# A change to a kernel

A Trainium2 kernel in raw Bass. Each change is traced through the code before it is run; then its result is given, and at the end why.

## The inputs

The reference program's inputs, by name, type and shape:

~~~text
x: float32 [8, 512, 512]
ctx_2048: float32 [8, 512, 1024]
mask_BxS2_fk1: float32 [8, 512]
L0_attn_pos: float32 [1023, 1, 512]
L0_attn_in_proj_weight: float32 [1536, 512]
L0_attn_in_proj_bias: float32 [1536]
L0_attn_pos_proj_weight: float32 [512, 512]
L0_attn_pos_proj_bias: float32 [512]
L0_attn_out_proj_weight: float32 [512, 512]
L0_attn_out_proj_bias: float32 [512]
L0_attn_r_w_bias: float32 [16, 32]
L0_attn_r_r_bias: float32 [16, 32]
L0_xattn_W_src: float32 [1024, 1024]
L0_xattn_b_src: float32 [1024]
L0_xattn_W_tgt: float32 [512, 512]
L0_xattn_b_tgt: float32 [512]
L0_xattn_W_out: float32 [512, 1024]
L0_xattn_b_out: float32 [512]
L0_ffn_w1: float32 [2048, 512]
L0_ffn_b1: float32 [2048]
L0_ffn_w2: float32 [512, 2048]
L0_ffn_b2: float32 [512]
~~~

## The kernel

This version passes the check below. Parts that the changes do not touch are left out, as marked.

~~~python
from contextlib import ExitStack
import concourse.bass as bass
from concourse import mybir
F32 = mybir.dt.float32
F16 = mybir.dt.float16
F8 = mybir.dt.float8e4
ALU = mybir.AluOpType
ACT = mybir.ActivationFunctionType
AX = mybir.AxisListType
P = 128
E = 512
KT = E // P
T = 8
B = 512
NB = B // P
H1, D1 = 16, 32
R = 16
C = 1024
CT = C // P
NBATCH = 8
H2, D2 = 8, 64
DV = D2 + 1
FF = 2048
FT = FF // P
WS = 64.0
EPS = 1e-5
NEG = -1e30
BQ, BO, BS, BG = 0, 3 * E, 4 * E, 4 * E + 2 * E
NROW = BG + H1 * R
def terms(a, b):
    return ((a[0], b[0]), (a[0], b[1]), (a[1], b[0]))
class Sems:
    def __init__(self, nc, ctx):
        self.nc, self.ctx = nc, ctx
    def __call__(self, name):
        return self.ctx.enter_context(self.nc.semaphore(name))
def wait_from(eng, sem, value):
    if not isinstance(value, int) or value > 0:
        eng.wait_ge(sem, value)
def all_stored(sp, w):
    for i in range(2):
        sp.wait_ge(w.st_out[i], 16 * 2 * 8 * NBATCH // 2)
    for i in range(3):
        sp.wait_ge(w.x1_out[i], 16 * len(range(i, NB * T, 3)))
def stand_alone(eng, sem):
    eng.sem_inc(sem, 1)
def layer_norm_factors(pool, w, mv, vs, out, done, at):
    pool.tensor_tensor(vs[:, :], mv[:, 1:2], w.consts[:, 1:2], ALU.add).then_inc(done, 1)
    pool.wait_ge(done, at + 1)
    pool.tensor_tensor(out[:, 0:1], vs[:, :], w.consts[:, 0:1], ALU.pow).then_inc(done, 1)
    pool.wait_ge(done, at + 2)
    pool.tensor_tensor(out[:, 2:3], mv[:, 0:1], out[:, 0:1], ALU.mult).then_inc(done, 1)
    pool.wait_ge(done, at + 3)
    pool.tensor_tensor(out[:, 1:2], w.consts[:, 2:3], out[:, 2:3], ALU.subtract).then_inc(done, 1)
def identity(nc, pool, ident, made):
    pool.memset(ident[:, :], 0.0).then_inc(made, 1)
    pool.wait_ge(made, 1)
    pool.affine_select(out=ident[:, :], in_=ident[:, :], compare_op=ALU.not_equal, fill=1.0, base=0,
                       pattern=[[-1, P]], channel_multiplier=1).then_inc(made, 1)
def scale_rows(act, raw, step):
    act.activation(raw, raw, ACT.Copy, scale=WS).then_inc(step, 1)
def negated_high_rows(dve, rows, raw, step):
    dve.tensor_scalar(rows, raw, -1.0, None, ALU.mult).then_inc(step, 1)
def split_rows(dve, rows, raw, ident, step):
    dve.scalar_tensor_tensor(out=rows, in0=rows, scalar=ident[0:2, 1:2], in1=raw, op0=ALU.mult,
                             op1=ALU.add).then_inc(step, 1)
def prepare_a(nc, ctx, d, w):
    sb = lambda name, shape, dt: ctx.enter_context(nc.sbuf_tensor(name, shape, dt))
# ... lines 69 to 79 left out
    trb = [ctx.enter_context(nc.psum_tensor(f"pa_tr{i}", [P, 512], F32)) for i in range(4)]
    posb = ctx.enter_context(nc.psum_tensor("pa_pos", [P, 512], F32))
    gb = [ctx.enter_context(nc.psum_tensor(f"pa_g{i}", [P, 512], F32)) for i in range(2)]
    g0b = ctx.enter_context(nc.psum_tensor("pa_gbias", [P, 512], F32))
# ... lines 84 to 93 left out
    POS_AT, G_AT = 12, 18
# ... lines 95 to 138 left out
        def _(pool):
            identity(nc, pool, w.ident, made)
            pool.memset(w.ones[:, :], 1.0).then_inc(made, 1)
            for i, c in enumerate((-0.5, EPS, 0.0, 1.0 / WS, 1.0 / WS)):
                pool.memset(w.consts[:, i:i + 1], c)
            pool.memset(pos_n[:, :], 0.0).then_inc(zeroed, 1)
            pool.memset(pb[:, :, :, :], 0.0).then_inc(zeroed, 1)
            pool.memset(w.rows[:, :], 0.0).then_inc(zeroed, 1)
# ... lines 147 to 159 left out
                mm.then_inc(pos_filled, 1)
            def position_weights():
                pe.wait_ge(pb_ready, 5)
                for e in range(KT):
                    for o in range(4):
                        mm = pe.matmul(gb[e // 2][:, (e % 2) * 256 + o * 64:(e % 2) * 256 + (o + 1) * 64],
                                       win_n[:, o, e * P:(e + 1) * P], pb[:, o, :, :].rearrange("p h r -> p (h r)"), start=True, stop=True)
                    if e % 2:
                        mm.then_inc(g_filled, 1)
                for o in range(4):
                    mm = pe.matmul(g0b[0:2, o * 64:(o + 1) * 64], bqr2[:, o, :],
                                   pb[:, o, :, :].rearrange("p h r -> p (h r)"), start=True, stop=True)
                mm.then_inc(g_filled, 1)
            pe.wait_ge(made, 2)
            seen = set()
            for n, (name, src, _, lo) in enumerate(jobs):
                if n == POS_AT:
                    projected_positions()
                if n == G_AT:
                    position_weights()
                if name not in seen:
                    pe.wait_ge(loaded[name], 16)
                    seen.add(name)
                if n >= 4:
                    pe.wait_ge(tr_lo, n - 3)
                for k in range(4):
                    mm = pe.transpose(trb[n % 4][:, k * P:(k + 1) * P], src[:, k * P:(k + 1) * P], w.ident[:, :])
                mm.then_inc(tr_filled, 1)
        @block.vector
        def _(dve):
            def biases_and_projected_positions():
                dve.wait_ge(loaded["small"], 16 * 12)
                dve.wait_ge(zeroed, 2)
                for q in range(2):
                    dve.tensor_tensor(bqr2[:, :, q], bcols[:, 1, :], bcols[:, 2, :], ALU.add).then_inc(step, 1)
                dve.tensor_tensor(raw[:, 0:E], raw[:, 0:E], rww[:, :], ALU.add).then_inc(step, 1)
                dve.wait_ge(pos_filled, 2)
                for q in range(4):
                    rows = slice(32 * q, 32 * q + 32)
                    dve.tensor_tensor(pb[rows, :, q, :], posb[rows, 256:256 + 4 * R].rearrange("p (o r) -> p o r", o=4),
                                      bcols[rows, 0, :].unsqueeze(2).to_broadcast([32, 4, R]),
                                      ALU.add).then_inc(pb_ready, 1)
                dve.wait_ge(step, 3)
                dve.sem_inc(pb_ready, 1)
            def position_weights():
                dve.wait_ge(g_filled, 3)
                dve.tensor_scalar(raw[:, BG:NROW], g0b[0:2, 0:256], WS, None, ALU.mult).then_inc(step, 1)
                for n in range(2):
                    dve.wait_ge(g_hi, n + 1)
                    dve.scalar_tensor_tensor(
                        out=w.gT[1][:, 2 * n:2 * n + 2, :, :].rearrange("p k h r -> p (k h r)"), in0=gb[n][:, :],
                        scalar=WS, in1=w.gT[0][:, 2 * n:2 * n + 2, :, :].rearrange("p k h r -> p (k h r)"),
                        op0=ALU.mult, op1=ALU.subtract).then_inc(g_lo, 1)
                dve.wait_ge(step, 6)
                negated_high_rows(dve, w.rows[0:2, BG:NROW], raw[:, BG:NROW], step)
                dve.wait_ge(step, 7)
                split_rows(dve, w.rows[0:2, BG:NROW], raw[:, BG:NROW], w.ident, step)
            for n, (name, _, hi, lo) in enumerate(jobs):
                if n == POS_AT:
                    biases_and_projected_positions()
                if n == POS_AT + 3:
                    dve.wait_ge(scaled, 1)
                    dve.wait_ge(zeroed, 3)
                    negated_high_rows(dve, w.rows[0:2, 0:BG], raw[:, 0:BG], step)
                if n == POS_AT + 5:
                    dve.wait_ge(step, 4)
                    split_rows(dve, w.rows[0:2, 0:BG], raw[:, 0:BG], w.ident, step)
                if n == G_AT:
                    position_weights()
                dve.wait_ge(tr_hi, n + 1)
                src = trb[n % 4][:, :].rearrange("p (k o) -> p k o", k=4)
                if lo is None:
                    dve.sem_inc(tr_lo, 1)
                else:
                    dve.scalar_tensor_tensor(out=lo, in0=src, scalar=WS, in1=hi, op0=ALU.mult,
                                             op1=ALU.subtract).then_inc(tr_lo, 1)
RING = 3
QUARTERS = 8 * NBATCH
class FirstHalf:
    STEPS = 16 * NB + 4
    SCORES_FIRST = (0, 0, 1, 1, 1, 1, 1, 1)
    SCORES = (1, 1, 2, 1, 2, 1, 2, 1)
    VALUES = (0, 1, 0, 1, 0, 1, 0, 1)
    VALUES_LAST = (1, 2, 1, 2, 2, 1, 2, 2)
    def __init__(self):
        counts = []
        for b in range(NB):
            counts += self.SCORES if b else self.SCORES_FIRST
            counts += self.VALUES if b < NB - 1 else self.VALUES_LAST
        at, self.by_step = 0, []
        for n in counts:
            self.by_step.append(list(range(at, at + n)))
            at += n
        assert at == QUARTERS, at
        self.first_uses = [("x", t) for t in range(T)] + [("c", n) for n in range(5)]
        order = list(self.first_uses)
        for g in range(self.STEPS):
            order += self.uses(g)
        self.use_no = {use: u for u, use in enumerate(order)}
        order = [("k", t) for t in range(T)] + [("q", 0)]
        for g in range(self.STEPS):
            order += self.projections(g)
        self.pj_no = {job: n for n, job in enumerate(order)}
    def quarters(self, g):
        return self.by_step[g] if 0 <= g < 16 * NB else []
    def tiles(self, g):
        return [8 * (g // 16) + g % 8] if 0 <= g < 16 * NB and g % 16 >= 8 else []
    def uses(self, g):
        b, t = g // 16, g % 8
        out = [("o", n) for n in self.tiles(g - 1)]
        if b < NB - 1 and (1 <= g % 16 <= 8):
            out.append(("x", 8 * (b + 1) + g % 16 - 1))
        return out + [("c", n + 5) for n in self.quarters(g) if n + 5 < QUARTERS]
    def turns(self, g):
        late = [use for use in self.uses(g - 1) if use[0] == "c"] if g else [("c", 4)]
        return late + [use for use in self.uses(g) if use[0] != "c"]
    def loads_after(self, g):
        return [use for use in self.uses(g + 1) if use[0] != "o"]
    def projections(self, g):
        b, t = g // 16, g % 8
        if g >= 16 * NB:
            return []
        if g % 16 < 8:
            out = [("v", 8 * b + t)]
            if b == 0:
                out += [("q", t + 1)] if t + 1 < T else []
                out.append(("p", t))
            return out
        return [(kind, 8 * (b + 1) + t) for kind in "qkp"] if b < NB - 1 else []
def phase_a(nc, ctx, d, w):
    sb = lambda name, shape, dt: ctx.enter_context(nc.sbuf_tensor(name, shape, dt))
    sem = Sems(nc, ctx)
    pair = lambda name, shape: [sb(f"{name}_{x}", shape, F16) for x in ("hi", "lo")]
    q, k = w.q, w.k
    v, prod = w.v, w.prod
    bd = sb("bd", [P, T, H1, T], F32)
    pr = sb("pr", [P, T, H1, T], F32)
    xT = pair("xT", [P, T, KT, P])
    xn, xn_ld = w.xn, w.xn_ld
    cn = [sb(f"cn{i}", [P, 512], F32) for i in range(2)]
    cT = [pair(f"cT{i}", [P, CT, 256]) for i in range(2)]
    rows16 = [pair(f"rows16_{i}", [P, 512]) for i in range(RING)]
    stage = [pair(f"stage{i}", [P, 512]) for i in range(2)]
    ctx1 = sb("ctx1", [P, E], F32)
    mx = ctx1[:, 0:T * H1]
    c1T = pair("c1T", [P, KT, P])
    x1 = [sb(f"x1_{i}", [P, E], F32) for i in range(3)]
    small = sb("small", [P, 42], F32)
    stats = [small[:, 6 * i:6 * i + 6] for i in range(3)]
    mv = [small[:, 18 + 2 * i:20 + 2 * i] for i in range(3)]
    rstd = [small[:, 24 + 3 * i:27 + 3 * i] for i in range(3)]
    mk = [small[:, 33 + 2 * i:35 + 2 * i] for i in range(2)]
    mks = [small[:, 37 + 2 * i:39 + 2 * i] for i in range(2)]
    vs = small[:, 41:42]
    bank = lambda name: ctx.enter_context(nc.psum_tensor(name, [P, 512], F32))
    pj_b = [bank(f"pj_b{i}") for i in range(3)]
    sm_b = [bank(f"sm_b{i}") for i in range(3)]
    om_b = [bank(f"om_b{i}") for i in range(2)]
    names = ("row_hi", "row_lo", "pj_filled", "pj_copied", "sm_filled", "sm_hi", "sm_lo", "om_filled", "om_used",
             "sc_prod", "sc_done", "av_prod", "av_half", "av_done", "probs", "exped", "ln_stats", "ln_mv", "ln_rstd",
             "ln_done", "mk_scaled")
    s = {n: sem("A_" + n) for n in names}
    turned = [sem(f"A_turned{i}") for i in range(RING)]
    res_ld = [sem(f"A_res_ld{i}") for i in range(3)]
    cn_ld, mk_ld = ([sem(f"A_{n}{i}") for i in range(2)] for n in ("cn_ld", "mk_ld"))
    ws_filled, ws_hi, ws_lo = (sem("A_ws_" + n) for n in ("filled", "hi", "lo"))
    st_out, x1_out = w.st_out, w.x1_out
    ctx_q = d.ctx.rearrange("b (hs st p) (kh k) -> b hs st p kh k", hs=2, st=2, kh=2)
    kt_out = w.kT_d.rearrange("b z (o p) s -> b z p o s", p=P)
    v_out = w.v_d.rearrange("b z (st p) o -> b z st p o", p=P)
    m_in = d.mask.rearrange("b (hs st p) -> b hs p st", hs=2, p=P)
    x_in = d.x.rearrange("t (nb p) e -> nb t p e", p=P)
    x1_o = w.x1_d.rearrange("t (nb p) e -> nb t p e", p=P)
    plan = FirstHalf()
    bank4 = lambda z: z[:, :].rearrange("p (j c) -> p j c", j=4)
    def ws_job(n):
        o, kk = n // 2, n % 2
        hi, lo = (z[:, 4 * kk:4 * kk + 4, o * P:(o + 1) * P] for z in w.wsT)
        return w.ws_n[o][:, kk * 512:(kk + 1) * 512], sm_b[n % 3], hi, lo
    def row_source(kind, i):
        return {"x": xn[i % 2], "c": cn[i % 2], "o": ctx1}[kind][:, :]
    def turned_into(kind, i, z):
        if kind == "x":
            return xT[z][:, i % T, :, :]
        if kind == "o":
            return c1T[z][:, :, :]
        return cT[(i // 4) % 2][z][:, 4 * (i % 2):4 * (i % 2) + 4, (i % 4) // 2 * P:((i % 4) // 2 + 1) * P]
    def wait_turned(pe, kind, i):
        u = plan.use_no[kind, i]
        pe.wait_ge(turned[u % RING], 32 * (u // RING + 1))
    with nc.Block() as block:
        @block.sync
        def _(sp):
            def load_rows(kind, i):
                if i >= 2:
                    sp.wait_ge(s["row_lo"], plan.use_no[kind, i - 2] + 1)
                if kind == "x":
                    sp.dma_start(xn[i % 2][:, :], x_in[i // T, i % T]).then_inc(xn_ld[i % 2], 16)
                else:
                    b, off = i // 8, i % 8
                    sp.dma_start(cn[i % 2][:, :], ctx_q[b, off // 4, (off % 4) // 2, :, off % 2, :]).then_inc(
                        cn_ld[i % 2], 16)
            def turn(kind, i):
                u = plan.use_no[kind, i]
                sp.wait_ge(s["row_lo"], u + 1)
                if kind == "x" and i >= T:
                    sp.wait_ge(s["pj_filled"], plan.pj_no["v", i - T] + 1)
                if kind == "o" and i:
                    sp.wait_ge(s["om_filled"], i)
                if kind == "c" and i >= 8:
                    sp.wait_ge(s["sm_filled"], 4 * (i // 4 - 1))
                for z in range(2):
                    sp.dma_start_transpose(turned_into(kind, i, z), rows16[u % RING][z][:, :]).then_inc(
                        turned[u % RING], 16)
            def load_mask(j):
                if j >= 2:
                    sp.wait_ge(s["mk_scaled"], j - 1)
                with nc.allow_non_contiguous_dma(reason="a mask as a column"):
                    sp.dma_start(mk[j % 2][:, :], m_in[j // 2, j % 2]).then_inc(mk_ld[j % 2], 16)
            def store_stage(n):
                sp.wait_ge(s["sm_lo"], n + 1)
                batch, hs, c = n // 8, (n % 8) // 4, n % 4
                for z in range(2):
                    if c < 2:
                        dst = kt_out[batch, z, :, 2 * c:2 * c + 2, hs * 256:(hs + 1) * 256]
                        src = stage[n % 2][z][:, :].rearrange("p (o s) -> p o s", o=2)
                    else:
                        dst = v_out[batch, z, 2 * hs + c - 2]
                        src = stage[n % 2][z][:, :]
                    sp.dma_start(dst, src).then_inc(st_out[n % 2], 16)
            def load_residual(n):
                if n >= 3:
                    sp.wait_ge(x1_out[n % 3], 16 * (n // 3))
                sp.dma_start(x1[n % 3][:, :], x_in[n // T, n % T]).then_inc(res_ld[n % 3], 16)
            def store_x1(n):
                sp.wait_ge(s["ln_done"], n + 1)
                sp.dma_start(x1_o[n // T, n % T], x1[n % 3][:, :]).then_inc(x1_out[n % 3], 16)
            load_mask(0)
            for i in range(2):
                load_rows("c", i)
            for kind, i in plan.first_uses:
                if kind == "x" or i < 4:
                    turn(kind, i)
                if (kind, i + 2) in plan.first_uses and (kind, i + 2) not in (("x", 0), ("x", 1)):
                    load_rows(kind, i + 2)
            for use in plan.loads_after(-1):
                load_rows(*use)
            for g in range(plan.STEPS):
                for n in plan.quarters(g - 1):
                    store_stage(n)
                for n in plan.tiles(g - 4):
                    store_x1(n)
                for use in plan.turns(g):
                    turn(*use)
                for use in plan.loads_after(g):
                    load_rows(*use)
                for n in plan.quarters(g):
                    if n % 4 == 2 and n + 2 < QUARTERS:
                        load_mask((n + 2) // 4)
                for n in plan.tiles(g - 1):
                    load_residual(n)
                if g == 16 * (NB - 1) + 8 and w.b_ld is not None:
                    sp.wait_ge(s["sc_done"], 8 * NB)
                    sp.dma_start(w.wt_n, d.tgt_w.rearrange("(o p) k -> p o k", p=P)).then_inc(w.b_ld["wt"], 16)
                    sp.dma_start(w.wx_n, d.xout_w.rearrange("(o p) k -> p o k", p=P)).then_inc(w.b_ld["wx"], 16)
                if g == 16 * (NB - 1) + 13 and w.b_ld is not None:
                    for n in range(0, NB * T, T):
                        sp.wait_ge(x1_out[n % 3], 16 * (n // 3 + 1))
                    sp.dma_start(w.x1n, w.x1_d.rearrange("b (tt p) e -> b p tt e", p=P)[0]).then_inc(w.x_ld, 16)
            if w.b_ld is None:
                all_stored(sp, w)
        @block.gpsimd
        def _(pool):
            def scale_mask(j):
                if j >= 2:
                    pool.wait_ge(s["sm_lo"], 4 * (j - 1))
                pool.wait_ge(mk_ld[j % 2], 16 * (j // 2 + 1))
                pool.tensor_tensor(mks[j % 2][:, :], mk[j % 2][:, :], w.consts[:, 3:5],
                                   ALU.mult).then_inc(s["mk_scaled"], 1)
            def row_lo(kind, i):
                u = plan.use_no[kind, i]
                hi, lo = rows16[u % RING]
                pool.wait_ge(s["row_hi"], u + 1)
                pool.tensor_tensor(lo[:, :], row_source(kind, i), hi[:, :], ALU.subtract).then_inc(s["row_lo"], 1)
            def norm_factors(n):
                pool.wait_ge(s["ln_mv"], n + 1)
                layer_norm_factors(pool, w, mv[n % 3], vs, rstd[n % 3], s["ln_rstd"], 4 * n)
            for use in plan.first_uses:
                row_lo(*use)
            scale_mask(0)
            for g in range(plan.STEPS):
                for n in plan.tiles(g - 3):
                    norm_factors(n)
                for use in plan.uses(g):
                    row_lo(*use)
                for n in plan.quarters(g):
                    if n % 4 == 2 and n + 2 < QUARTERS:
                        scale_mask((n + 2) // 4)
        @block.tensor
        def _(pe):
            def weight_transposes(n):
                src, bank, _, _ = ws_job(n)
                pe.wait_ge(w.ws_ld[n // 4], 32)
                if n >= 3:
                    pe.wait_ge(ws_lo, n - 2)
                for j in range(4):
                    mm = pe.transpose(bank[:, j * P:(j + 1) * P], src[:, j * P:(j + 1) * P], w.ident[:, :])
                mm.then_inc(ws_filled, 1)
            def projection(kind, i):
                t, n = i % T, plan.pj_no[kind, i]
                if kind == "p":
                    rel = slice(T - 1 - t, 2 * T - 1 - t)
                    rhs = [z[:, :, :, rel] for z in w.gT]
                    bias = w.rows[:, BG:NROW].rearrange("p (h r) -> p h r", h=H1)[:, :, rel]
                    out = pj_b[n % 3][:, 0:P].rearrange("p (h r) -> p h r", h=H1)
                else:
                    a = "qkv".index(kind)
                    rhs = [z[:, :, a * E:(a + 1) * E] for z in w.winT]
                    bias, out = w.rows[:, a * E:(a + 1) * E], pj_b[n % 3][:, :]
                wait_turned(pe, "x", i)
                if n >= 3:
                    pe.wait_ge(s["pj_copied"], n - 2)
                for j in range(KT):
                    for m, (a, c) in enumerate(terms([z[:, t, j, :] for z in xT], [z[:, j] for z in rhs])):
                        pe.matmul(out, a, c, start=(j == 0 and m == 0), stop=False)
                pe.matmul(out, w.ones[:, 0:P], bias, start=False, stop=True).then_inc(s["pj_filled"], 1)
            def output_projection(n):
                wait_turned(pe, "o", n)
                if n >= 2:
                    pe.wait_ge(s["om_used"], n - 1)
                out = om_b[n % 2][:, :]
                for j in range(KT):
                    for m, (a, c) in enumerate(terms([z[:, j, :] for z in c1T], [z[:, j, :] for z in w.woT])):
                        pe.matmul(out, a, c, start=(j == 0 and m == 0), stop=False)
                pe.matmul(out, w.ones[:, 0:P], w.rows[:, BO:BS], start=False, stop=True).then_inc(s["om_filled"], 1)
            def context_products(n):
                c, buf, out = n % 4, (n // 4) % 2, sm_b[n % 3]
                if n >= 3:
                    pe.wait_ge(s["sm_lo"], n - 2)
                if c == 0:
                    for i in range(4):
                        wait_turned(pe, "c", n + i)
                if c < 2:
                    for o in range(2):
                        rows = slice((2 * c + o) * P, (2 * c + o + 1) * P)
                        dst = out[:, o * 256:(o + 1) * 256]
                        for j in range(CT):
                            for m, (a, z) in enumerate(terms([z[:, j, rows] for z in w.wsT],
                                                             [z[:, j, :] for z in cT[buf]])):
                                pe.matmul(dst, a, z, start=(j == 0 and m == 0), stop=False)
                        mm = pe.matmul(dst, w.rows[:, BS + (2 * c + o) * P:BS + (2 * c + o + 1) * P],
                                       w.ones[:, 0:256], start=False, stop=True)
                else:
                    cols = slice((c - 2) * P, (c - 1) * P)
                    for j in range(CT):
                        for m, (a, z) in enumerate(terms([z[:, j, cols] for z in cT[buf]],
                                                         [z[:, j, E:2 * E] for z in w.wsT])):
                            pe.matmul(out[:, :], a, z, start=(j == 0 and m == 0), stop=False)
                    mm = pe.matmul(out[:, :], w.ones[:, 0:P], w.rows[:, BS + E:BS + 2 * E], start=False, stop=True)
                mm.then_inc(s["sm_filled"], 1)
            for t in range(T):
                weight_transposes(2 * t)
                weight_transposes(2 * t + 1)
                projection("k", t)
            projection("q", 0)
            pe.wait_ge(ws_lo, 16)
            for g in range(plan.STEPS):
                for n in plan.tiles(g - 2):
                    output_projection(n)
                for n in plan.quarters(g):
                    context_products(n)
                for kind, i in plan.projections(g):
                    projection(kind, i)
        @block.scalar
        def _(act):
            def row_hi(kind, i):
                u = plan.use_no[kind, i]
                if u >= RING:
                    act.wait_ge(turned[u % RING], 32 * (u // RING))
                if kind == "x":
                    act.wait_ge(xn_ld[i % 2], 16 * (i // 2 + 1))
                elif kind == "c":
                    act.wait_ge(cn_ld[i % 2], 16 * (i // 2 + 1))
                else:
                    act.wait_ge(s["av_done"], i + 1)
                act.activation(rows16[u % RING][0][:, :], row_source(kind, i), ACT.Copy).then_inc(s["row_hi"], 1)
            def copy_projection(kind, i):
                b, t, n = i // T, i % T, plan.pj_no[kind, i]
                if b:
                    if kind in "qk":
                        act.wait_ge(s["sc_done"], 8 * b)
                    elif kind == "p":
                        act.wait_ge(s["probs"], 6 * (b - 1) + 1)
                    else:
                        act.wait_ge(s["av_prod"], 8 * b)
                act.wait_ge(s["pj_filled"], n + 1)
                dst = {"q": q, "k": k, "v": v, "p": bd}[kind]
                src = pj_b[n % 3]
                src = src[:, 0:P].rearrange("p (h r) -> p h r", h=H1) if kind == "p" else src[:, :]
                act.activation(dst[:, t], src, ACT.Copy, scale=1.0 / WS).then_inc(s["pj_copied"], 1)
            def stage_hi(n):
                act.wait_ge(s["sm_filled"], n + 1)
                if n >= 2:
                    act.wait_ge(st_out[n % 2], 32 * (n // 2))
                scale = 1.0 / WS
                if n % 4 >= 2:
                    act.wait_ge(s["mk_scaled"], n // 4 + 1)
                    scale = mks[(n // 4) % 2][:, n % 4 - 2:n % 4 - 1]
                act.activation(stage[n % 2][0][:, :], sm_b[n % 3][:, :], ACT.Copy, scale=scale).then_inc(s["sm_hi"], 1)
            def normalize(n):
                act.wait_ge(s["ln_rstd"], 4 * n + 4)
                f = rstd[n % 3]
                act.activation(x1[n % 3][:, :], x1[n % 3][:, :], ACT.Identity, bias=f[:, 1:2],
                               scale=f[:, 0:1]).then_inc(s["ln_done"], 1)
            def exponentials(b):
                act.wait_ge(s["probs"], 6 * b + 3)
                act.activation(pr[:, :, :, :], pr[:, :, :, :], ACT.Exp, scale=D1 ** -0.5).then_inc(s["exped"], 1)
            def weights_hi(n):
                _, bank, hi, _ = ws_job(n)
                act.wait_ge(ws_filled, n + 1)
                act.activation(hi, bank4(bank), ACT.Copy, scale=WS).then_inc(ws_hi, 1)
            firsts = list(plan.first_uses)
            for use in firsts[:3]:
                row_hi(*use)
            for t in range(T):
                weights_hi(2 * t)
                weights_hi(2 * t + 1)
                for use in firsts[3 + t:4 + t]:
                    row_hi(*use)
                copy_projection("k", t)
            for use in firsts[3 + T:]:
                row_hi(*use)
            copy_projection("q", 0)
            for g in range(plan.STEPS):
                for use in plan.uses(g):
                    row_hi(*use)
                if g % 16 == 8 and g < 16 * NB:
                    exponentials(g // 16)
                for n in plan.quarters(g):
                    stage_hi(n)
                for kind, i in plan.projections(g):
                    copy_projection(kind, i)
                for n in plan.tiles(g - 3):
                    normalize(n)
        @block.vector
        def _(dve):
            def stage_lo(n):
                scale = mks[(n // 4) % 2][:, n % 4 - 2:n % 4 - 1] if n % 4 >= 2 else 1.0 / WS
                hi, lo = stage[n % 2]
                dve.wait_ge(s["sm_hi"], n + 1)
                dve.scalar_tensor_tensor(out=lo[:, :], in0=sm_b[n % 3][:, :], scalar=scale, in1=hi[:, :],
                                         op0=ALU.mult, op1=ALU.subtract).then_inc(s["sm_lo"], 1)
            def score_products(b, t):
                if t == 0:
                    dve.wait_ge(s["pj_copied"], max(plan.pj_no["k", 8 * b + i] for i in range(T)) + 1)
                    if b:
                        dve.wait_ge(s["av_done"], 8 * b)
                else:
                    dve.wait_ge(s["sc_done"], 8 * b + t)
                dve.wait_ge(s["pj_copied"], plan.pj_no["q", 8 * b + t] + 1)
                dve.tensor_tensor(prod[:, :, :], q[:, t, :].unsqueeze(1).to_broadcast([P, T, E]), k[:, :, :],
                                  ALU.mult).then_inc(s["sc_prod"], 1)
            def score_sums(b, t):
                dve.wait_ge(s["sc_prod"], 8 * b + t + 1)
                dve.tensor_reduce(pr[:, t].rearrange("p h s -> p s h"),
                                  prod[:, :, :].rearrange("p s (h d) -> p s h d", h=H1), AX.X,
                                  ALU.add).then_inc(s["sc_done"], 1)
            def softmax(b):
                flat = pr[:, :, :, :].rearrange("p t h s -> p (t h) s")
                wide = mx.unsqueeze(2).to_broadcast([P, T * H1, T])
                n = 6 * b
                dve.wait_ge(s["sc_done"], 8 * b + 8)
                dve.wait_ge(s["pj_copied"], max(plan.pj_no["p", 8 * b + i] for i in range(T)) + 1)
                dve.tensor_tensor(flat, flat, bd[:, :, :, :].rearrange("p t h s -> p (t h) s"),
                                  ALU.add).then_inc(s["probs"], 1)
                dve.wait_ge(s["probs"], n + 1)
                if b:
                    dve.wait_ge(s["row_lo"], plan.use_no["o", 8 * b - 1] + 1)
                dve.tensor_reduce(mx, flat, AX.X, ALU.max).then_inc(s["probs"], 1)
                dve.wait_ge(s["probs"], n + 2)
                dve.tensor_tensor(flat, flat, wide, ALU.subtract).then_inc(s["probs"], 1)
                dve.wait_ge(s["exped"], b + 1)
                dve.tensor_reduce(mx, flat, AX.X, ALU.add).then_inc(s["probs"], 1)
                dve.wait_ge(s["probs"], n + 4)
                dve.reciprocal(mx, mx).then_inc(s["probs"], 1)
                dve.wait_ge(s["probs"], n + 5)
                dve.tensor_tensor(flat, flat, wide, ALU.mult).then_inc(s["probs"], 1)
            def context_products(b, t):
                if t == 0:
                    dve.wait_ge(s["probs"], 6 * b + 6)
                    dve.wait_ge(s["pj_copied"], max(plan.pj_no["v", 8 * b + i] for i in range(T)) + 1)
                else:
                    dve.wait_ge(s["av_done"], 8 * b + t)
                by_head = lambda z: z[:, :, :].rearrange("p s (h d) -> p s h d", h=H1)
                probs = pr[:, t].rearrange("p h s -> p s h").unsqueeze(3).to_broadcast([P, T, H1, D1])
                dve.tensor_tensor(by_head(prod), probs, by_head(v), ALU.mult).then_inc(s["av_prod"], 1)
            def context_sums(b, t):
                n = 8 * b + t
                dve.wait_ge(s["av_prod"], n + 1)
                dve.tensor_tensor(prod[:, 0:4, :], prod[:, 0:4, :], prod[:, 4:8, :], ALU.add).then_inc(s["av_half"], 1)
                dve.wait_ge(s["av_half"], 2 * n + 1)
                dve.tensor_tensor(prod[:, 0:2, :], prod[:, 0:2, :], prod[:, 2:4, :], ALU.add).then_inc(s["av_half"], 1)
                if n:
                    dve.wait_ge(s["row_lo"], plan.use_no["o", n - 1] + 1)
                dve.wait_ge(s["av_half"], 2 * n + 2)
                dve.tensor_tensor(ctx1[:, :], prod[:, 0, :], prod[:, 1, :], ALU.add).then_inc(s["av_done"], 1)
            def residual_and_moments(n):
                i = n % 3
                dve.wait_ge(s["om_filled"], n + 1)
                dve.wait_ge(res_ld[i], 16 * (n // 3 + 1))
                dve.scalar_tensor_tensor(out=x1[i][:, :], in0=om_b[n % 2][:, :], scalar=1.0 / WS, in1=x1[i][:, :],
                                         op0=ALU.mult, op1=ALU.add).then_inc(s["om_used"], 1)
                dve.wait_ge(s["om_used"], n + 1)
                dve.bn_stats(stats[i][:, :], x1[i][:, :]).then_inc(s["ln_stats"], 1)
                dve.wait_ge(s["ln_stats"], n + 1)
                dve.bn_aggr(mv[i][:, :], stats[i][:, :]).then_inc(s["ln_mv"], 1)
            for n in range(16):
                _, bank, hi, lo = ws_job(n)
                dve.wait_ge(ws_hi, n + 1)
                dve.scalar_tensor_tensor(out=lo, in0=bank4(bank), scalar=WS, in1=hi, op0=ALU.mult,
                                         op1=ALU.subtract).then_inc(ws_lo, 1)
            for g in range(plan.STEPS):
                b, t = g // 16, g % 8
                if g < 16 * NB and g % 16 < 8:
                    score_products(b, t)
                    score_sums(b, t)
                    for n in plan.tiles(g - 2):
                        residual_and_moments(n)
                elif g < 16 * NB:
                    if t == 0:
                        softmax(b)
                    context_products(b, t)
                    for n in plan.tiles(g - 2):
                        residual_and_moments(n)
                    context_sums(b, t)
                else:
                    for n in plan.tiles(g - 2):
                        residual_and_moments(n)
                for n in plan.quarters(g):
                    stage_lo(n)
def phase_b(nc, ctx, d, w):
    sb = lambda name, shape, dt: ctx.enter_context(nc.sbuf_tensor(name, shape, dt))
    sem = Sems(nc, ctx)
    pair = lambda name, shape: [sb(f"{name}_{x}", shape, F16) for x in ("hi", "lo")]
    wtT, wxT, w1T = pair("wtT", [P, KT, E]), pair("wxT", [P, 2 * KT, E]), pair("w1T", [P, KT, FF])
    w2T = sb("w2T", [P, FT, E], F8)
    rows_b = sb("rows_b", [P, E], F16)
    b2q = sb("b2q", [P, E], F16)
    b1, bt = sb("b1", [P, FT], F32), sb("bt", [P, 4], F32)
    ident16 = sb("ident16", [P, P], F16)
    x1n, x2 = w.x1n, w.q[:, 4:8, :]
    o, pf = w.k[:, 0:4, :], w.k[:, 4:8, :]
    x1T = pair("x1T", [P, KT, B])
    qf = [sb(f"qf{i}", [P, B], F32) for i in range(2)]
    qn = pair("qn", [P, 4, B])
    q1 = sb("q1", [P, H2, B], F16)
    q2 = sb("q2", [P, H2, B], F16)
    k2 = sb("k2", [P, H2, B], F16)
    k1 = sb("k1", [P, H2, B], F16)
    v_hi, v_lo = sb("v_hi", [P, 4, H2, DV], F16), sb("v_lo", [P, 4, E], F16)
    mz = sb("mz", [P, 8, DV], F16)
    mrow = sb("mrow", [P, B], F32)
    mneg = sb("mneg", [P, B], F32)
    mcol = sb("mcol", [P, 4], F32)
    mbias = sb("mbias", [P, 4], F32)
    junk = sb("junk", [P, B], F16)
    mx = sb("mxb", [P, 2, 4], F32)
    ph = pair("p", [P, 4, B])
    rden = sb("rden", [P, 2, 4], F32)
    oT = pair("oT", [P, KT, B])
    x2T = pair("x2T", [P, KT, B])
    hq = sb("hq", [P, FT, B], F8)
    w1_n = [z[:, 2 * i:2 * i + 2, :].rearrange("p a b -> p (a b)").bitcast(F32) for z in x2T for i in range(2)]
    w2_n = [hq[:, 4 * i:4 * i + 4, :].rearrange("p a b -> p (a b)").bitcast(F32) for i in range(4)]
    raw, b2_n = [oT[i][0:(2, P)[i], 0:2, :].rearrange("p a b -> p (a b)").bitcast(F32) for i in range(2)]
    f16o = [sb(f"f16o{i}", [P, E], F16) for i in range(2)]
    stats = [sb(f"statsb{i}", [P, 6], F32) for i in range(4)]
    mv = [sb(f"mvb{i}", [P, 2], F32) for i in range(8)]
    rstd = [sb(f"rstdb{i}", [P, 3], F32) for i in range(8)]
    vs = sb("vsb", [P, 1], F32)
    bank = lambda name: ctx.enter_context(nc.psum_tensor(name, [P, 512], F32))
    st_b = [bank(f"b_st{i}") for i in range(2)]
    sx_b = [bank(f"b_sx{i}") for i in range(2)]
    ff_b = [bank(f"b_ff{i}") for i in range(2)]
    av_b, mr_b = bank("b_av"), bank("b_mr")
    tq_b, om_b = [*st_b, mr_b, av_b], [*sx_b, *ff_b]
    names = ("xt_filled", "xt_hi", "xt_lo", "q_filled", "q_masked", "q_hi", "q_lo", "m_made", "sx_filled", "sx_max",
             "negm", "mr_filled", "mr_copied", "st_filled", "st_exp", "p_hi", "p_lo", "av_filled", "o_rden",
             "o_norm", "ot_filled", "ot_hi", "ot_lo", "om_filled", "om_used", "x2t_filled", "x2t_hi", "x2t_lo",
             "f1_filled", "relu", "f2_filled", "f2_used", "f2_sum", "l2_stats", "l2_mv", "l2_rstd", "l2_done",
             "l3_stats", "l3_mv", "l3_rstd", "l3_done", "m_ld", "k_ld", "v_ld",
             "rows_ld", "cols_ld", "made", "rows_made", "step", "wq_filled", "wq_hi", "wq_lo", "w1_filled", "w1_hi", "w1_lo",
             "w2_filled", "w2_done")
    s = {n: sem("B_" + n) for n in names}
    GROUPS = ((0, 1), (1, 2), (2, 4))
    qs_ld = [[sem(f"B_qs_ld{i}{a}") for a in range(2)] for i in range(len(GROUPS))]
    xr_ld = [sem(f"B_xr_ld{i}") for i in range(4)]
    out_st = [sem(f"B_out_st{i}") for i in range(4)]
    w1_ld, w2_ld = ([sem(f"B_{n}_ld{i}") for i in range(4)] for n in ("w1", "w2"))
    alone = {e: sem(f"B_alone_{e}") for e in ("sp", "dve", "pe", "act")}
    x1_in = w.x1_d.rearrange("b (tt p) e -> b p tt e", p=P)
    k_in = w.kT_d.rearrange("b z (h d) s -> b z d h s", h=H2)
    v_in = w.v_d.rearrange("b z (st p) o -> b z p st o", p=P)
    m_col = d.mask.rearrange("b (st p) -> b p st", p=P)
    out_o = d.out.rearrange("b (tt p) e -> b tt p e", p=P)
    col = lambda z, i: z[:, :, i * P:(i + 1) * P]
    bank4 = lambda z: z[:, :].rearrange("p (j c) -> p j c", j=4)
    jobs = [(w.wt_n[:, o_, :], col(wtT[0], o_), col(wtT[1], o_)) for o_ in range(4)]
    jobs += [(w.wx_n[:, o_, k * 512:(k + 1) * 512], col(wxT[0][:, 4 * k:4 * k + 4, :], o_),
              col(wxT[1][:, 4 * k:4 * k + 4, :], o_)) for o_ in range(4) for k in range(2)]
    w2_dst = lambda n: col(w2T[:, 4 * (n % 4):4 * (n % 4) + 4, :], n // 4)
    with nc.Block() as block:
        @block.sync
        def _(sp):
            def load_heads(b, first):
                if not first:
                    sp.wait_ge(s["p_lo"], 16 * b)
                    stand_alone(sp, alone["sp"])
                sp.dma_start(mrow[:, :], d.mask[b].unsqueeze(0).to_broadcast([P, B])).then_inc(s["m_ld"], 16)
                with nc.allow_non_contiguous_dma(reason="a mask as a column"):
                    sp.dma_start(mcol[:, :], m_col[b]).then_inc(s["m_ld"], 16)
# ... lines 781 to 792 left out
            def load_x1(b):
                sp.wait_ge(s["xt_filled"], 4 * b)
                stand_alone(sp, alone["sp"])
                sp.dma_start(x1n[:, :, :], x1_in[b]).then_inc(w.x_ld, 16)
            def load_residual(b, tt, first):
                if not first:
                    sp.wait_ge(out_st[tt], 16 * b)
                    stand_alone(sp, alone["sp"])
                sp.dma_start(x2[:, tt, :], x1_in[b][:, tt, :]).then_inc(xr_ld[tt], 16)
# ... lines 802 to 811 left out
            def store(b, tt):
                sp.wait_ge(s["l3_done"], 4 * b + tt + 1)
                stand_alone(sp, alone["sp"])
                sp.dma_start(out_o[b, tt], x2[:, tt, :]).then_inc(out_st[tt], 16)
            def load_weights(n):
                if n >= 4:
                    sp.wait_ge(s["w1_filled"], n - 3)
                sp.dma_start(w1_n[n % 4], d.w1[n * P:(n + 1) * P, :]).then_inc(w1_ld[n % 4], 16)
                if n >= 4:
                    sp.wait_ge(s["w2_filled"], n - 3)
                sp.dma_start(w2_n[n % 4], d.w2[n // 4 * P:(n // 4 + 1) * P, n % 4 * 512:(n % 4 + 1) * 512]
                             ).then_inc(w2_ld[n % 4], 16)
# ... lines 824 to 870 left out
        def _(pe):
            def transposes(bank, src, done):
                for j in range(4):
                    mm = pe.transpose(bank[:, j * P:(j + 1) * P], src[:, j * P:(j + 1) * P], w.ident[:, :])
                mm.then_inc(done, 1)
            def products(out, operands, bias, done, start=True):
                for n, (a, c) in enumerate(operands):
                    end = bias is None and done is not None and n == len(operands) - 1
                    mm = pe.matmul(out, a, c, start=(start and n == 0), stop=end)
                if bias is not None:
                    mm = pe.matmul(out, bias[0], bias[1], start=False, stop=True)
                if done is not None:
                    mm.then_inc(done, 1)
            def x1_transposes(b, first):
                pe.wait_ge(w.x_ld, 16 * (b + 1))
                for tt in range(4):
                    if not first:
                        pe.wait_ge(s["ot_lo"], 4 * (b - 1) + tt + 1)
                    transposes(tq_b[tt], x1n[:, tt, :], s["xt_filled"])
            def queries(b, i, part=slice(None)):
                if i == 0:
                    pe.wait_ge(s["xt_lo"], 4 * b + 4)
                products(tq_b[i][:, :], [t for j in range(KT) for t in terms([col(z, i)[:, j] for z in wtT],
                                                                             [z[:, j, :] for z in x1T])][part],
                         None, s["q_filled"] if part.stop is None else None, start=part.start is None)
            def scores(b, h, half):
                for tt in (2 * half, 2 * half + 1):
                    if h or tt >= 2:
                        pe.wait_ge(s["sx_max"], 32 * b + 4 * h + tt - 1)
                    pe.matmul(sx_b[tt % 2][:, :], q1[:, h, tt * P:(tt + 1) * P], k1[:, h, :], start=True,
                              stop=True).then_inc(s["sx_filled"], 1)
            def maximum_row(b, h):
                pe.wait_ge(s["negm"], 8 * b + h + 1)
                for tt in range(4):
                    mm = pe.matmul(mr_b[0:DV, tt * P:(tt + 1) * P], mz[:, 4 * (h % 2) + tt, :], ident16[:, :],
                                   start=True, stop=True)
                mm.then_inc(s["mr_filled"], 1)
# ... lines 908 to 931 left out
            def weight_transposes(n):
                for src, ld, bank, name, last_reader in ((w1_n, w1_ld, ff_b[n % 2], "w1", "w2_done"),
                                                         (w2_n, w2_ld, ff_b[1 - n % 2], "w2", "w1_lo")):
                    pe.wait_ge(ld[n % 4], 16 * (n // 4 + 1))
                    if n:
                        pe.wait_ge(s[last_reader], n)
                    transposes(bank, src[n % 4], s[name + "_filled"])
# ... lines 939 to 1004 left out
            def output_rest(b):
                pe.wait_ge(s["ot_lo"], 4 * b + 4)
                for tt in range(4):
                    products(om_b[tt][:, :], [t for j in range(KT) for t in terms(
                        [col(z, tt)[:, j] for z in oT], [z[:, KT + j, :] for z in wxT])],
                             (w.ones[:, 0:P], rows_b[:, :]), s["om_filled"], start=False)
# ... lines 1011 to 1023 left out
            def x2_transposes(b):
                for tt in range(4):
                    pe.wait_ge(s["l2_done"], 4 * b + tt + 1)
                    transposes(om_b[tt], x2[:, tt, :], s["x2t_filled"])
# ... lines 1028 to 1052 left out
        def _(act):
            def hi(dst, src, filled, count, done, scale=1.0):
                act.wait_ge(filled, count)
                act.activation(dst, src, ACT.Copy, scale=scale).then_inc(done, 1)
            def maximum_row(b, h):
                act.wait_ge(s["mr_filled"], 8 * b + h + 1)
                act.activation(q2[D2:DV, h, :], mr_b[D2:DV, :], ACT.Copy).then_inc(s["mr_copied"], 1)
            def normalize(l, b, tt):
                act.wait_ge(s[l + "_rstd"], 4 * (4 * b + tt) + 4)
                f = rstd[tt + (4 if l == "l3" else 0)]
                act.activation(x2[:, tt, :], x2[:, tt, :], ACT.Identity, bias=f[:, 1:2],
                               scale=f[:, 0:1]).then_inc(s[l + "_done"], 1)
            def weights_high(n):
                hi(col(w1T[0], n), bank4(ff_b[n % 2]), s["w1_filled"], n + 1, s["w1_hi"], WS)
                act.wait_ge(s["w2_filled"], n + 1)
                act.activation(w2_dst(n), bank4(ff_b[1 - n % 2]), ACT.Copy, saturate=False).then_inc(s["w2_done"], 1)
            def relu(b, f):
                if b is None:
                    return weights_high(f)
                act.wait_ge(s["f1_filled"], 16 * b + f + 1)
                stand_alone(act, alone["act"])
                act.activation(hq[:, f, :], ff_b[f % 2][:, :], ACT.Relu, bias=b1[:, f:f + 1], scale=1.0 / WS,
                               saturate=False).then_inc(s["relu"], 1)
            def exponentials(b, h, half):
                for st in (2 * half, 2 * half + 1):
                    act.wait_ge(s["st_filled"], 32 * b + 4 * h + st + 1)
                    if h:
                        act.wait_ge(s["p_lo"], 16 * b + 2 * (h - 1) + half + 1)
                    act.activation(pf[:, st, :], st_b[st % 2][:, :], ACT.Exp, bias=mbias[:, st:st + 1],
                                   scale=D2 ** -0.5).then_inc(s["st_exp"], 1)
            def exponentials_high(b, h, half):
                if h:
                    act.wait_ge(s["av_filled"], 8 * b + h)
                part = slice(2 * half, 2 * half + 2)
                hi(ph[0][:, part, :], pf[:, part, :], s["st_exp"], 32 * b + 4 * h + 2 * half + 2, s["p_hi"])
            def x1_hi(b):
                for tt in range(4):
                    hi(col(x1T[0], tt), bank4(tq_b[tt]), s["xt_filled"], 4 * b + tt + 1, s["xt_hi"])
            def queries_hi(b, i):
                hi(qn[0][:, i, :], qf[i % 2][:, :], s["q_masked"], 4 * b + i + 1, s["q_hi"])
# ... lines 1093 to 1113 left out
            def x2_hi(b):
                for tt in range(4):
                    hi(col(x2T[0], tt), bank4(om_b[tt]), s["x2t_filled"], 4 * b + tt + 1, s["x2t_hi"])
# ... lines 1117 to 1150 left out
        def _(dve):
            def low(dst, bank, hi, done, count, out):
                dve.wait_ge(done, count)
                dve.tensor_tensor(dst, bank, hi, ALU.subtract).then_inc(out, 1)
            def weights_low(dst, bank, hi, done, count, out):
                dve.wait_ge(done, count)
                dve.scalar_tensor_tensor(out=dst, in0=bank4(bank), scalar=WS, in1=hi, op0=ALU.mult,
                                         op1=ALU.subtract).then_inc(out, 1)
            def w1_low(ff, n):
                if ff is None:
                    weights_low(col(w1T[1], n), ff_b[n % 2], col(w1T[0], n), s["w1_hi"], n + 1, s["w1_lo"])
            def moments(l, x, n, i):
                dve.bn_stats(stats[i % 4][:, :], x).then_inc(s[l + "_stats"], 1)
                dve.wait_ge(s[l + "_stats"], n + 1)
                stand_alone(dve, alone["dve"])
                dve.bn_aggr(mv[i][:, :], stats[i % 4][:, :]).then_inc(s[l + "_mv"], 1)
            def masks(b):
                dve.wait_ge(s["m_ld"], 32 * (b + 1))
                dve.tensor_scalar(mneg[:, :], mrow[:, :], 0.0, NEG, ALU.is_equal, ALU.mult).then_inc(s["m_made"], 1)
                dve.tensor_scalar(mbias[:, :], mcol[:, :], 0.0, NEG, ALU.is_equal, ALU.mult).then_inc(s["m_made"], 1)
                dve.wait_ge(s["m_made"], 3 * b + 2)
                stand_alone(dve, alone["dve"])
                dve.tensor_scalar(mrow[:, :], mrow[:, :], 1.0 / WS, None, ALU.mult).then_inc(s["m_made"], 1)
            def queries_masked(b, i):
                if i == 0:
                    dve.wait_ge(s["m_made"], 3 * b + 3)
                dve.wait_ge(s["q_filled"], 4 * b + i + 1)
                if i >= 2:
                    dve.wait_ge(s["q_lo"], 4 * b + i - 1)
                dve.scalar_tensor_tensor(out=qf[i % 2][:, :], in0=tq_b[i][:, :], scalar=bt[:, i:i + 1],
                                         in1=mrow[:, :], op0=ALU.add, op1=ALU.mult).then_inc(s["q_masked"], 1)
            def queries_low(b, i):
                low(qn[1][:, i, :], qf[i % 2][:, :], qn[0][:, i, :], s["q_hi"], 4 * b + i + 1, s["q_lo"])
# ... lines 1184 to 1195 left out
            def exponentials_low(b, h, half):
                part = slice(2 * half, 2 * half + 2)
                low(ph[1][:, part, :], pf[:, part, :], ph[0][:, part, :], s["p_hi"], 16 * b + 2 * h + half + 1,
                    s["p_lo"])
            def normalized(b, h):
# ... lines 1201 to 1253 left out
            def x1_low(b):
                for tt in range(4):
                    low(col(x1T[1], tt), bank4(tq_b[tt]), col(x1T[0], tt), s["xt_hi"], 4 * b + tt + 1, s["xt_lo"])
# ... lines 1257 to 1264 left out
            def x2_low(b):
                for tt in range(4):
                    low(col(x2T[1], tt), bank4(om_b[tt]), col(x2T[0], tt), s["x2t_hi"], 4 * b + tt + 1, s["x2t_lo"])
# ... lines 1268 to 1305 left out
def decoder_layer(nc, d, stop_after=None):
    w = Names()
    w.x1_d = nc.dram_tensor("x1_scratch", [T, B, E], F32).ap() if stop_after is None else d.x1_d
    w.kT_d = nc.dram_tensor("kT_scratch", [NBATCH, 2, E, B], F16).ap() if stop_after is None else d.kT_d
    w.v_d = nc.dram_tensor("v_scratch", [NBATCH, 2, B, E], F16).ap() if stop_after is None else d.v_d
    with ExitStack() as both:
        keep = lambda ctx, name, shape, dt: ctx.enter_context(nc.sbuf_tensor(name, shape, dt))
# ... lines 1313 to 1345 left out
_INS = {"x": "x", "ctx": "ctx_2048", "mask": "mask_BxS2_fk1", "pos": "L0_attn_pos", "in_w": "L0_attn_in_proj_weight",
# ... lines 1347 to 1351 left out
def kernel(**inputs):
# ... lines 1353 to 1358 left out
    for short, name in _INS.items():
        a = _np.ascontiguousarray(inputs[name])
        arrays[f"in_{short}_dram"] = a
        d.__dict__[short] = (nc.dram_tensor(f"in_{short}_dram", a.shape, _mybir.dt.from_np(a.dtype),
                                            kind="ExternalInput").ap())
    d.out = nc.dram_tensor("out_0_dram", (T, B, E), F32, kind="ExternalOutput").ap()
# ... lines 1365 to 1367 left out
~~~

## The check

Each version is built for the chip and then run in the instruction-level simulator with its race detector on. The run must end, and the outputs must be finite and agree with the reference within bounds. A version can fail by a data race, a semaphore race, a deadlock, NaN or inf, wrong values, a read of memory that it has not written, or a refusal by the build. The simulator fills memory that was never written with NaN and refuses most reads of bytes that still belong to an earlier tile. The race detector takes semaphore waits and drains, with what follows from them, as order. Queue order serves between TensorE's matmuls and transposes, except in the row-tile case below; on another engine it does not order a compute instruction's write after an earlier compute instruction's read, whatever the distance. It also counts as data races, when nothing orders them, two engines on one PSUM bank and 32-partition quadrant, reads included; two matmuls from different row tiles of one tiling mode into one bank and quadrant; and two Pool instructions in which different Q7 cores both read or both write the same 16 partitions, the cores being counted from each operand's start partition. A wait on an engine's compute instruction covers its earlier compute instructions. Most reads of SBUF or PSUM bytes last written under another tensor's name are refused, padding included.

## Change 1, to the kernel above

~~~diff
--- before.py
+++ after.py
@@ -238,9 +238,9 @@
 class FirstHalf:
     STEPS = 16 * NB + 4
     SCORES_FIRST = (0, 0, 1, 1, 1, 1, 1, 1)
-    SCORES = (1, 1, 2, 1, 2, 1, 2, 1)
-    VALUES = (0, 1, 0, 1, 0, 1, 0, 1)
-    VALUES_LAST = (1, 2, 1, 2, 2, 1, 2, 2)
+    SCORES = (2, 1, 1, 2, 1, 1, 2, 1)
+    VALUES = (2, 1, 1, 0, 0, 0, 0, 0)
+    VALUES_LAST = (2, 2, 2, 2, 2, 1, 1, 1)
     def __init__(self):
         counts = []
         for b in range(NB):
@@ -405,12 +405,16 @@
             for use in plan.loads_after(-1):
                 load_rows(*use)
             for g in range(plan.STEPS):
-                for n in plan.quarters(g - 1):
-                    store_stage(n)
                 for n in plan.tiles(g - 4):
                     store_x1(n)
                 for use in plan.turns(g):
-                    turn(*use)
+                    if use[0] == "c":
+                        turn(*use)
+                for n in plan.quarters(g - 1):
+                    store_stage(n)
+                for use in plan.turns(g):
+                    if use[0] != "c":
+                        turn(*use)
                 for use in plan.loads_after(g):
                     load_rows(*use)
                 for n in plan.quarters(g):
@@ -587,9 +591,9 @@
                 for use in firsts[3 + t:4 + t]:
                     row_hi(*use)
                 copy_projection("k", t)
+            copy_projection("q", 0)
             for use in firsts[3 + T:]:
                 row_hi(*use)
-            copy_projection("q", 0)
             for g in range(plan.STEPS):
                 for use in plan.uses(g):
                     row_hi(*use)
@@ -638,6 +642,8 @@
                 dve.tensor_reduce(mx, flat, AX.X, ALU.max).then_inc(s["probs"], 1)
                 dve.wait_ge(s["probs"], n + 2)
                 dve.tensor_tensor(flat, flat, wide, ALU.subtract).then_inc(s["probs"], 1)
+                for part in plan.quarters(16 * b + 7):
+                    stage_lo(part)
                 dve.wait_ge(s["exped"], b + 1)
                 dve.tensor_reduce(mx, flat, AX.X, ALU.add).then_inc(s["probs"], 1)
                 dve.wait_ge(s["probs"], n + 4)
@@ -682,6 +688,8 @@
                 b, t = g // 16, g % 8
                 if g < 16 * NB and g % 16 < 8:
                     score_products(b, t)
+                    for n in plan.quarters(g - 1):
+                        stage_lo(n)
                     score_sums(b, t)
                     for n in plan.tiles(g - 2):
                         residual_and_moments(n)
@@ -689,14 +697,17 @@
                     if t == 0:
                         softmax(b)
                     context_products(b, t)
+                    if t:
+                        for n in plan.quarters(g - 1):
+                            stage_lo(n)
                     for n in plan.tiles(g - 2):
                         residual_and_moments(n)
                     context_sums(b, t)
                 else:
+                    for n in plan.quarters(g - 1):
+                        stage_lo(n)
                     for n in plan.tiles(g - 2):
                         residual_and_moments(n)
-                for n in plan.quarters(g):
-                    stage_lo(n)
 def phase_b(nc, ctx, d, w):
     sb = lambda name, shape, dt: ctx.enter_context(nc.sbuf_tensor(name, shape, dt))
     sem = Sems(nc, ctx)
~~~

### Trace

1. The hunks, in order.
- Plan tuples: SCORES, VALUES and VALUES_LAST move context quarters, and with them the `c` uses, to other steps.
- Sync: in step g the `c` turns (rows16 into cT) go ahead of `store_stage(quarters(g-1))`; `o` and `x` turns stay behind it.
- Scalar: `copy_projection("q", 0)` goes ahead of `row_hi` for `firsts[11:]`, that is c3 and c4.
- Softmax: `stage_lo` of `quarters(16*b+7)` between the subtract and the `exped` wait (sm_b, stage, mks).
- Vector loop: `stage_lo` handles `quarters(g-1)` after the products instead of `quarters(g)` at the end.

2. Counts. SCORES_FIRST gives 6. SCORES gives 2+1+1+2+1+1+2+1 = 11, three times 33. VALUES gives 4, three times 12. VALUES_LAST gives 10+3 = 13. 6+33+12+13 = 64 = QUARTERS, so the assert holds. Block 0: quarters 0..5 at steps 2..7, 6 and 7 at step 8, 8 at 9, 9 at 10. Step 16 has 10 and 11, step 17 has 12.

3. Is each `stage_lo` issued once and in order? g=0 takes `quarters(-1)`, empty. g=1..7 take steps 0..6. g=8 takes step 7 inside softmax, and `if t:` skips the loop copy. g=9..15 take 8..14. g=16 takes 15 through the score branch. g=64 takes 63 through the else branch. All 64 are present and ascending, so `sm_lo` counts keep their meaning. The loop name `part` leaves softmax's `n = 6 * b` intact.

4. Can three ring slots deadlock with two `c` uses in a step? `x` appears for g%16 in 1..8 and `o` for 9..15 and 0, never both, so a step has at most 3 uses. `row_hi` for u waits on the turn of u-3, hence always a use of an earlier step. Non-`c` uses of g-1 are turned in sync step g-1. `c` uses of g-1 are turned at the start of sync step g, now behind `store_x1(tiles(g-4))` only. That store needs `ln_done` from Scalar step g-1. Step 8: uses are x, c11, c12 after x, c10 in step 7; c11 needs the x of step 7, c12 needs c10, turned at sync step 8 before the store of quarter 5. No cycle.

5. Does the earlier `c` turn still have room in cT? It waits `sm_filled >= 4*(i//4-1)`, with i = n'+5 and n' in step g-1; the count is at most n'+1. For c16 it is 12, quarter 11, TensorE step 16, and the turn is in sync step 17. The same wait protects cT from the readers of two batches ago, so losing the store's `sm_lo` wait in front loses nothing. `row_lo >= u+1` covers both rows16 halves, since the pool waited for `row_hi`.

6. Do the context products get their rows in time? Quarter n with n%4 = 0 needs c(n+3), a use in the step of quarter n-2. At most two quarters share a step, so n-2 is in step g-1 or before and is turned by sync step g. Tightest: quarter 12 at step 17 needs c15, used at step 16 (quarter 10), turned at sync 17 before any store. Quarter 8 at step 9 needs c11, used at step 8, turned at sync 9. Both close.

7. PSUM slots. `context_products(n)` waits `sm_lo >= n-2`, which is `stage_lo(n-3)`. Quarter n-3 is in step g-1 at the latest, so Vector issues it in step g. In front of it stand score products, needing q and k copies of Scalar step g-1 or before and `sc_done`/`av_done`, or context products, needing `av_done`, or at t=0 softmax's opening. None needs TensorE step g. `sm_lo` also keeps TensorE off bank n%3, and `sm_hi` orders the Scalar read before the Vector read, so there is no bank conflict.

8. Stage slots. `stage_hi(n)` waits on the store of n-2. With quarters n-2 and n-1 in step g-1 and n, n+1 in g, the store runs in sync step g and needs `stage_lo` in Vector step g, which needs `sm_hi` of Scalar step g-1. Sound. Each lo write follows `sm_hi(n)`, behind the `st_out` wait, so the DMA has finished reading the slot.

9. Is softmax at step 8 circular? Its `stage_lo(5)` needs `stage_hi(5)` of Scalar step 7. `exponentials(0)` comes after the row_hi of step 8 and before `stage_hi(6)`, `stage_hi(7)`. `stage_hi(7)` needs the store of 5, released before Vector waits for `exped`. For b=0 the `p` copies end in Scalar step 7. Copies of `p` for the next block wait for `probs` 6(b-1)+1, emitted before the inserted call. Closed.

10. Masks. `scale_mask(j)` runs in the step of n = 4j-2 and waits `sm_lo 4(j-1)`, i.e. `stage_lo(n-3)`, Vector step g. Vector gets there without the pool's `scale_mask`; its later `context_sums` needs `row_lo` of `o`, which the pool issued before `scale_mask`. The wait covers both mks readers of batch j-2. `load_mask(j)` is at the end of sync step g and needs only earlier pool work; `stage_hi(4j+2)` is later. No cycle.

11. Row loads. `loads_after(g)` fetches up to two `c` tiles of g+1; the second waits on the `row_lo` of i-2, in step g or before. cn has two slots, and the wait keeps `cn_ld` increments apart. Does `turned` let u+3 satisfy the wait for u? `row_hi(u+3)` waits for u in full, so no.

12. Moved q copy. It is pj job 8, after the k jobs, so `pj_copied` order is unchanged. TensorE's q0 needs only x0 turned and earlier copies, not c3 or c4; `row_hi(c3)` (u=11) needs c0 (u=8). Closed.

13. Vector neighbours. `score_sums` still waits on `sc_prod`, `context_sums` on `av_prod`, and ctx1 writes on `row_lo`. The inserted instruction touches stage, sm_b and mks only. The reciprocal chain keeps its `probs` waits. The operands of `stage_lo` itself are unchanged: one PSUM tensor, one SBUF tensor, F16 output in SBUF.

14. Tail. Quarters 61, 62, 63 sit in steps 61, 62, 63; Vector step 64 and sync step 64 finish 63. The `wt_n`/`wx_n` load keeps its `sc_done` wait and the x1n load its `x1_out` waits (tile 24 is stored in sync step 60, before 61). The bytes behind these names are set in the left-out part of `decoder_layer`; the loads neither move nor lose a wait.

15. No fault stands. The riskiest new access is the `c` turn ahead of the stores, closed by `sp.wait_ge(s["sm_filled"], 4 * (i // 4 - 1))`; the riskiest dependence is the later `stage_lo`, closed by n-3 always lying in an earlier step. The forecast is a pass.

Verdict before the run: it passes the check (chance of passing: 93 in 100).

### Result

The version passed the check. It also gave the right result on a Trainium2 chip.

## Why change 1 passed

A near version deadlocked:

~~~text
DeadlockException: Deadlock detected!
simulate(): machine quiescent with 55 timeline(s) still parked — deadlock:
  core 0 I-1487: parked on SemWait { wait: SyncWait { sync_type: semaphore, id: 133, ant_name: Some("A_row_hi"), wait_mode: sem_ge_imm, wait_value: Some(30), wait_reg: None }, receive_overhead_ns: 35 }
  core 0 I-3011: parked on SemWait { wait: SyncWait { sync_type: semaphore, id: 156, ant_name: Some("A_turned2"), wait_mode: sem_ge_imm, wait_value: Some(320), wait_reg: None }, receive_overhead_ns: 29 }
[cut]
~~~

From that version to this one:

~~~diff
--- before.py
+++ after.py
@@ -643,6 +643,6 @@
                 dve.wait_ge(s["probs"], n + 2)
                 dve.tensor_tensor(flat, flat, wide, ALU.subtract).then_inc(s["probs"], 1)
-                for n in plan.quarters(16 * b + 7):
-                    stage_lo(n)
+                for part in plan.quarters(16 * b + 7):
+                    stage_lo(part)
                 dve.wait_ge(s["exped"], b + 1)
                 dve.tensor_reduce(mx, flat, AX.X, ALU.add).then_inc(s["probs"], 1)
~~~

The easiest place to break was the new loop inside `softmax(b)`. That function sets `n = 6 * b` and uses it again below the loop, in `dve.wait_ge(s["probs"], n + 4)` and `n + 5`. Here `for part in plan.quarters(16 * b + 7):` leaves `n` alone, so block 0 waits for 4 after four `probs` increments.

The near version looped with `for n in ...`. `quarters(7)` is [5], so `n` became 5 and, after the fourth increment, Vector waited for `probs` 9. Only later Vector instructions raise that semaphore, so the wait can never end. This is plain Python scoping, seen in the code.

The message fits, though its printed part does not name the `probs` wait. Context use `o0` is number 29 in the plan. Scalar cannot make its high half without `av_done` 1, so `A_row_hi` 30 stays unmet, likely the pool's `row_lo`. `A_turned2` 320 is the full turn of use 29, likely TensorE's `output_projection(0)`.

The rest of the reschedule holds because at most two quarters share a step: `sm_lo >= n - 2` always refers to a quarter of an earlier step, and the earlier `c` turns keep their `sm_filled` wait.

The trace in hindsight. The forecast was right. Step 3 decided it: the name `part` "leaves softmax's `n = 6 * b` intact", the very difference from the near version. Steps 7 to 10 close the slot, stage, softmax and mask cycles. Recounting confirms 64 quarters, 10 and 11 at step 16, use 27 waiting on 24, and tile 24 stored in sync step 60. No conclusion is false, but two details are. Step 6 says that c15 is turned at sync 17 "before any store"; `store_x1` of tile 5 (`tiles(13)`) stands ahead of it, as step 4 allows, and that store needs only `ln_done` of Scalar step 16. Steps 5 and 10 say "batches" and "batch j-2" where the code counts groups of four quarters, half a batch each (`i // 4`, `m_in[j // 2, j % 2]`); the waits cover those groups. Step 14 rests on left-out lines of `decoder_layer` for the bytes behind `wt_n`, `wx_n` and `x1n`; the pass settles that for the simulator, and the stated chip run gave the right result.

To carry over. When a loop is inserted into a function whose later waits are computed from a local, check that the loop variable does not rebind that local, and recompute the next wait value with the first block's numbers.
